# A change to a kernel

A Trainium2 kernel in raw Bass. Each change is traced through the code before it is run; then its result is given, and at the end why.

## The inputs

The reference program's inputs, by name, type and shape:

~~~text
x: float32 [16, 112, 256]
ctx_1024: float32 [16, 375, 256]
L0_xattn_Wq: float32 [256, 256]
L0_xattn_bq: float32 [256]
L0_xattn_Wk: float32 [256, 256]
L0_xattn_bk: float32 [256]
L0_xattn_Wv: float32 [256, 256]
L0_xattn_bv: float32 [256]
L0_ffn_w_router: float32 [256, 8]
L0_ffn_w_gating: float32 [256, 8]
L0_ffn_w_gate: float32 [8, 256, 1024]
L0_ffn_w_up: float32 [8, 256, 1024]
L0_ffn_w_down: float32 [8, 1024, 256]
~~~

## The kernel

This version passes the check below. Parts that the changes do not touch are left out, as marked.

~~~python
import concourse.bass as bass
from concourse import mybir
from contextlib import ExitStack
def xattn_ffn_kernel(nc, x, ctx, wq, bq, wk, bk, wv, bv, w_router, w_gating, w_gate, w_up, w_down, out):
    fp32, fp32r = mybir.dt.float32, mybir.dt.float32r
    ALU, ACT, AX = mybir.AluOpType, mybir.ActivationFunctionType, mybir.AxisListType
    B, TQ, D = x.shape
    TK = ctx.shape[1]
    E, _, F = w_gate.shape
    P = 128
    DK = D // P
    KT = 3
    KP = TK // KT
    SK = TK + TK % 2
    PAIRS = B // 2
    TP = 2 * TQ
    T = B * TQ
    CH = 4
    TC = T // CH
    BC = B // CH
# ... lines 21 to 27 left out
    SCALE = float(D) ** -0.5
    EPS = 1e-5
    TEMP = 0.1
    DMA = 16
    x_v = x.rearrange("b q d -> q b d")
    out_v = out.rearrange("b q d -> q b d")
    ctx_v = ctx.rearrange("(n two) (p t) d -> n p two (t d)", two=2, t=KT)
# ... lines 35 to 37 left out
    cw_dram = nc.dram_tensor("cw_dram", (E, T), fp32).ap()
    es = ExitStack()
    with es:
        def sb(name, shape, dt=fp32):
            return es.enter_context(nc.sbuf_tensor(name, shape, dt))
        def sem(name):
            return es.enter_context(nc.semaphore(name))
        def at_least(engine, semaphore, count):
            if not isinstance(count, int) or count > 0:
                engine.wait_ge(semaphore, count)
        ident = sb("ident", [P, P])
        ones = sb("ones", [P, TQ])
        eps_c = sb("eps_c", [TQ, B])
        power_c = sb("power_c", [TQ, B])
        zero_c = sb("zero_c", [TQ, B])
        b_raw = sb("b_raw", [P, 2, DK])
# ... lines 54 to 61 stand in the diff
        wv_hi = sb("wv_hi", [P, DK, D], fp32r)
        wv_lo = sb("wv_lo", [P, DK, D], fp32r)
        wr_raw = sb("wr_raw", [P, DK, 2 * E])
        wr_hi = sb("wr_hi", [P, DK, 2 * E], fp32r)
        wr_lo = sb("wr_lo", [P, DK, 2 * E], fp32r)
        xs = sb("xs", [TQ, B, D])
        h_in_hi = sb("h_in_hi", [P, DK, T], fp32r)
        h_in_lo = sb("h_in_lo", [P, DK, T], fp32r)
        w_raw = sb("w_raw", [P, 3, DK * FH])
        w_hi = sb("w_hi", [P, HALVES, 3, DK * FH], fp32r)
        w_lo = sb("w_lo", [P, HALVES, 3, DK * FH], fp32r)
        cn_hi, cn_lo = [w[0:KP, HALVES - 1, :, :].rearrange("p a n -> p (a n)")[:, 0:4 * KT * D]
# ... lines 74 to 76 left out
        ctx_nat = sb("ctx_nat", [KP, 2, KT * D])
        xt_hi = sb("xt_hi", [P, DK, TP], fp32r)
        xt_lo = sb("xt_lo", [P, DK, TP], fp32r)
        q_hi = sb("q_hi", [P, DK, TP], fp32r)
        q_lo = sb("q_lo", [P, DK, TP], fp32r)
        at_hi = sb("at_hi", [P, DK, TP], fp32r)
        at_lo = sb("at_lo", [P, DK, TP], fp32r)
        pt_hi = sb("pt_hi", [KP, 2, KT, TQ], fp32r)
        pt_lo = sb("pt_lo", [KP, 2, KT, TQ], fp32r)
        st_hi = sb("st_hi", [P, DK, TP], fp32r)
        st_lo = sb("st_lo", [P, DK, TP], fp32r)
        bn1 = sb("bn1", [TQ, B, 6])
        mv1 = sb("mv1", [TQ, B, 2])
        bn2 = sb("bn2", [TQ, 2, 6])
        mv2 = sb("mv2", [TQ, 2, 2])
        var1, rstd1, shift1, bias1 = (sb(n, [TQ, B]) for n in ("var1", "rstd1", "shift1", "bias1"))
        var2, rstd2, shift2, bias2 = (sb(n, [TQ, 2]) for n in ("var2", "rstd2", "shift2", "bias2"))
        q_bk = sb("q_bk", [TQ, 2])
        top = sb("top", [TQ, 2])
        top_all = sb("top_all", [TQ, 2])
        neg_top = sb("neg_top", [TQ, 2])
        mass = sb("mass", [TQ, 2])
# ... lines 99 to 104 stand in the diff
        cw_sum = sb("cw_sum", [TQ, B])
        cw_t = sb("cw_t", [TQ, E, B])
        cw_rows = sb("cw_rows", [P, TQ])
        cw_all = sb("cw_all", [P, T])
        acc = sb("acc", [P, DK, T])
        acc_f = acc[:, :, :].rearrange("p k t -> p (k t)")
        ctx_raw = acc_f[0:KP, 0:2 * KT * D].rearrange("p (b n) -> p b n", b=2)
        at0 = 2 * KT * D
        xn = acc_f[0:TQ, at0:at0 + 2 * D].rearrange("p (b n) -> p b n", b=2)
        at0 += 2 * D
        probs = acc_f[0:TQ, at0:at0 + 2 * TK].rearrange("p (b n) -> p b n", b=2)
        at0 += 2 * TK
# ... lines 117 to 122 stand in the diff
        hs_f = hs[:, :, :, :].rearrange("p a s t -> p (a s t)")
        wt = [hs_f[:, i * DK * D:(i + 1) * DK * D].rearrange("p (k n) -> p k n", k=DK) for i in range(4)]
        wqt_hi, wqt_lo, wkt_hi, wkt_lo = wt
        act = sb("act", [P, 2, TC])
        hid = sb("hid", [P, 2, TC])
        wqk_raw = [w.rearrange("p s t -> p (s t)")[:, 0:DK * D].rearrange("p (k n) -> p k n", k=DK) for w in (act[:, :, :], hid[:, :, :])]
# ... lines 129 to 135 stand in the diff
        ps_a = ps[0:TQ, 6, :].rearrange("p (b n) -> p b n", b=2)
        ps_at = ps[:, 6, 0:DK * TP].rearrange("p (k t) -> p k t", k=DK)
        ps_o = ps[0:TQ, 6, :].rearrange("p (b n) -> p b n", b=2)
# ... lines 139 to 160 stand in the diff
        at_ready, o_ready, x2t_ready, logits_ready = sem("at_ready"), sem("o_ready"), sem("x2t_ready"), sem("logits_ready")
        xt_hi_done, ct_hi_done, q_hi_done, probs_done = sem("xt_hi_done"), sem("ct_hi_done"), sem("q_hi_done"), sem("probs_done")
        pt_hi_done, mix_done, at_hi_done, st_hi_done = sem("pt_hi_done"), sem("mix_done"), sem("at_hi_done"), sem("st_hi_done")
        xt_lo_done, ct_lo_done, q_lo_done, pt_lo_done = sem("xt_lo_done"), sem("ct_lo_done"), sem("q_lo_done"), sem("pt_lo_done")
        at_lo_done, st_lo_done = sem("at_lo_done"), sem("st_lo_done")
        stats1_done, xn_done = sem("stats1_done"), sem("xn_done")
        stats2_done, xn2_done = sem("stats2_done"), sem("xn2_done")
        top_done, top_all_done, neg_top_done, mass_inverted = sem("top_done"), sem("top_all_done"), sem("neg_top_done"), sem("mass_inverted")
        x1_done, logits_done = sem("x1_done"), sem("logits_done")
        norm_step, bias1_done, bias2_done = sem("norm_step"), sem("bias1_done"), sem("bias2_done")
        bv_added, cn_hi_done, cn_lo_done = sem("bv_added"), sem("cn_hi_done"), sem("cn_lo_done")
        ctx_in, nat_in, h_in_done = sem("ctx_in"), sem("nat_in"), sem("h_in_done")
        cw_step, lg_exp, cw_ready, cw_rows_ready, cw_rows_done, cw_stored = (
            sem(n) for n in ("cw_step", "lg_exp", "cw_ready", "cw_rows_ready", "cw_rows_done", "cw_stored"))
        cw_in = [sem(f"cw_in{c}") for c in range(CH)]
        w_in, w_hi_done, w_done = sem("w_in"), sem("w_hi_done"), sem("w_done")
        gate_ready, up_ready, down_ready = sem("gate_ready"), sem("up_ready"), sem("down_ready")
        act_done, hid_done, hid_hi_done, hid_lo_done = sem("act_done"), sem("hid_done"), sem("hid_hi_done"), sem("hid_lo_done")
        part_done, acc_done = sem("part_done"), sem("acc_done")
        y_ready, y_done, stored = sem("y_ready"), sem("y_done"), sem("stored")
        def inside(p):
            return not isinstance(p, int) or 0 <= p < PAIRS
        def three(w_high, w_low, m_high, m_low):
            return [(w_high, m_high), (w_high, m_low), (w_low, m_high)]
        def accumulate(dst, passes, first=True, last=True):
            for i, (w, m) in enumerate(passes):
                ins = nc.tensor.matmul(dst, w, m, start=first and i == 0, stop=last and i == len(passes) - 1)
            return ins
        def low(dst, src, high):
            return nc.vector.tensor_tensor(dst, src, high.bitcast(fp32), ALU.subtract)
        def half_weights(parts, half):
            gate = parts[:, half, 0, :].rearrange("p (k f) -> p k f", k=DK)
            up = parts[:, half, 1, :].rearrange("p (k f) -> p k f", k=DK)
            down = parts[:, half, 2, :].rearrange("p (t d) -> p t d", t=FT)
            return gate, up, down
        pieces = [(i, slice(j * 512, (j + 1) * 512)) for i in range(3) for j in range(DK * FH // 512)]
# ... lines 197 to 217 stand in the diff
            def load_nat(p):
                sp.wait_ge(cn_lo_done, 2 * p)
                sp.dma_start(ctx_nat[:], ctx_v[p]).then_inc(nat_in, DMA)
            def keep_input(p):
                sp.wait_ge(st_hi_done, p + 1)
                sp.wait_ge(st_lo_done, p + 1)
                sp.dma_start(h_in_hi[:, :, bass.ds(p * TP, TP)].bitcast(fp32), st_hi[:, :, :].bitcast(fp32)).then_inc(h_in_done, DMA)
                sp.dma_start(h_in_lo[:, :, bass.ds(p * TP, TP)].bitcast(fp32), st_lo[:, :, :].bitcast(fp32)).then_inc(h_in_done, DMA)
            def load_weights(e, half):
                at_least(sp, w_done, 2 * e + half)
                for i, v in enumerate((gate_v, up_v)):
                    sp.dma_start(w_raw[:, i, :].rearrange("p (k f) -> p k f", k=DK), v[e, half]).then_inc(w_in, DMA)
                sp.dma_start(w_raw[:, 2, :].rearrange("p (t d) -> p t d", t=FT), down_v[e, half]).then_inc(w_in, DMA)
# ... lines 231 to 238 stand in the diff
            load_nat(2)
            with sp.Fori(2, PAIRS - 2) as p:
                load_ctx(p + 2)
                load_nat(p + 1)
                keep_input(p - 2)
            load_nat(PAIRS - 1)
            load_weights(0, 1)
            for p in range(PAIRS - 4, PAIRS):
                keep_input(p)
            sp.wait_ge(cw_rows_done, 1)
            sp.dma_start(cw_dram.rearrange("e (b t) -> (e b) t", t=TQ), cw_rows[:, :]).then_inc(cw_stored, DMA)
            sp.wait_ge(cw_stored, DMA)
            for c in range(CH):
                load_cw(0, c)
            with sp.Fori(0, E - 1) as e:
                load_weights(e + 1, 0)
                load_weights(e + 1, 1)
                for c in range(CH):
                    sp.wait_ge(part_done, 2 * CH * e + CH + c + 1)
                    load_cw(e + 1, c)
            for c in range(CH):
                sp.wait_ge(y_done, c + 1)
                sp.dma_start(out_v[:, c * BC:(c + 1) * BC, :], xs[:, c * BC:(c + 1) * BC, :]).then_inc(stored, DMA)
            sp.wait_ge(stored, DMA * CH)
        @block.gpsimd
        def _(pool):
            nc.gpsimd.memset(ident[:], 0.0).then_inc(zeros_set, 1)
# ... lines 266 to 272 left out
            pool.wait_ge(zeros_set, 1)
            nc.gpsimd.affine_select(out=ident[:], in_=ident[:], compare_op=ALU.not_equal, fill=1.0, base=0,
                                    pattern=[[-1, P]], channel_multiplier=1).then_inc(consts_set, 1)
            pool.wait_ge(consts_set, 1)
            def norm_terms(mv, var, root, shift, bias, n, steps, done):
                nc.gpsimd.tensor_tensor(var, mv[:, :, 1], eps_c[:, 0:n], ALU.add).then_inc(norm_step, 1)
                pool.wait_ge(norm_step, steps + 1)
                nc.gpsimd.tensor_tensor(root, var, power_c[:, 0:n], ALU.pow).then_inc(norm_step, 1)
                pool.wait_ge(norm_step, steps + 2)
                nc.gpsimd.tensor_tensor(shift, mv[:, :, 0], root, ALU.mult).then_inc(norm_step, 1)
                pool.wait_ge(norm_step, steps + 3)
# ... lines 284 to 290 stand in the diff
                    nc.gpsimd.tensor_tensor(cn_lo[:, bass.ds(p % 2, 1), b, :, :], ctx_nat[:, b, :].rearrange("p (s t d) -> p s t d", s=1, t=KT),
                                            cn_hi[:, bass.ds(p % 2, 1), b, :, :].bitcast(fp32), ALU.subtract).then_inc(cn_lo_done, 1)
            def add_bv(p):
                pool.wait_ge(xn_done, p + 1)
                for b in range(2):
                    rows = xs[:, bass.ds(2 * p + b, 1), :]
                    ins = nc.gpsimd.tensor_tensor(rows, rows, bv_all[:, None, :], ALU.add)
                ins.then_inc(bv_added, 1)
            def low_weights(e, half):
                n = 2 * e + half
                pool.wait_ge(w_hi_done, n + 1)
                for i, s in pieces:
                    ins = nc.gpsimd.tensor_tensor(w_lo[:, half, i, s], w_raw[:, i, s], w_hi[:, half, i, s].bitcast(fp32), ALU.subtract)
                ins.then_inc(w_done, 1)
            def pair(p):
                if inside(p - 2):
                    norm2_terms(p - 2)
                if inside(p + 1):
# ... lines 309 to 315 stand in the diff
            pool.wait_ge(bv_in, DMA)
            add_bv(0)
            pair(0)
            low_weights(0, 0)
            pair(1)
            with pool.Fori(2, PAIRS - 2) as p:
                pair(p)
            for p in range(PAIRS - 2, PAIRS + 2):
                pair(p)
            def add_part(k, c):
# ... lines 326 to 328 left out
                nc.gpsimd.tensor_tensor(a, a, part[:, c % 2, :, :], ALU.add).then_inc(acc_done, 1)
# ... lines 330 to 341 left out
            with pool.Fori(1, E - 1) as e:
                expert(e)
            expert(E - 1, last=True)
        @block.scalar
        def _(sc):
            def norm1(p):
                for b in range(2):
                    i = bass.ds(2 * p + b, 1)
                    ins = nc.scalar.activation(xn[:, b, :], xs[:, i, :], ACT.Identity, bias=bias1[:, i], scale=rstd1[:, i])
                ins.then_inc(xn_done, 1)
            def norm2(p):
                sc.wait_ge(bias2_done, p + 1)
                for b in range(2):
                    ins = nc.scalar.activation(xn2[:, b, :], xs[:, bass.ds(2 * p + b, 1), :], ACT.Identity,
                                               bias=bias2[:, b:b + 1], scale=rstd2[:, b:b + 1])
                ins.then_inc(xn2_done, 1)
            def xt_high(p):
                sc.wait_ge(xt_ready, p + 1)
                nc.scalar.copy(xt_hi[:], ps_x).then_inc(xt_hi_done, 1)
            def ct_high(p, b):
                sc.wait_ge(ct_ready, 2 * p + b + 1)
                nc.scalar.copy(ct_hi[:, b, :, 0:TK], ps_c).then_inc(ct_hi_done, 1)
            def q_high(p):
                sc.wait_ge(q_ready, p + 1)
                for j in range(DK):
                    ins = nc.scalar.activation(q_hi[:, j, :], ps_x[:, j, :], ACT.Identity, bias=qbias[:, j:j + 1])
                ins.then_inc(q_hi_done, 1)
            def exponentials(p):
                sc.wait_ge(neg_top_done, p + 1)
                for b in range(2):
                    nc.scalar.activation(probs[:, b, :], ps_s[b][:, 0:TK], ACT.Exp, bias=neg_top[:, b:b + 1],
                                         accum_out=mass[:, b:b + 1]).then_inc(probs_done, 1)
            def pt_high(p, b):
                sc.wait_ge(pt_ready, 2 * p + b + 1)
                nc.scalar.copy(pt_hi[:, b, :, :], ps_p[b]).then_inc(pt_hi_done, 1)
            def normalise(p):
                sc.wait_ge(mix_ready, p + 1)
                sc.wait_ge(mass_inverted, p + 1)
# ... lines 380 to 382 left out
            def at_high(p):
                sc.wait_ge(at_ready, p + 1)
                nc.scalar.copy(at_hi[:], ps_at).then_inc(at_hi_done, 1)
            def st_high(p):
                sc.wait_ge(x2t_ready, p + 1)
                at_least(sc, h_in_done, 2 * DMA * p)
                nc.scalar.copy(st_hi[:], ps_x2).then_inc(st_hi_done, 1)
            def cn_high(p):
                sc.wait_ge(nat_in, DMA * (p + 1))
                at_least(sc, mix_ready, p - 1)
                for b in range(2):
                    nc.scalar.copy(cn_hi[:, bass.ds(p % 2, 1), b, :, :],
                                   ctx_nat[:, b, :].rearrange("p (s t d) -> p s t d", s=1, t=KT)).then_inc(cn_hi_done, 1)
            def high_weights(e, half, some=pieces):
                n = 2 * e + half
                sc.wait_ge(w_in, 3 * DMA * (n + 1))
                at_least(sc, down_ready, CH * (n - 1))
# ... lines 400 to 403 left out
            def activate(e, s):
                n = STEPS * e + s
                sc.wait_ge(gate_ready, n + 1)
                at_least(sc, hid_done, n - 1)
                nc.scalar.activation(act[:, s % 2, :], ps_g[s % 2], ACT.Silu).then_inc(act_done, 1)
                sc.wait_ge(hid_done, n + 1)
                nc.scalar.copy(hs[:, 0, s % HS, :], hid[:, s % 2, :]).then_inc(hid_hi_done, 1)
            for i, hi in enumerate((wqt_hi, wkt_hi)):
                sc.wait_ge(wt_ready, i + 1)
                nc.scalar.copy(hi, ps_wt[i]).then_inc(wt_hi_done, 1)
            sc.wait_ge(bias1_done, 1)
            norm1(0)
            sc.wait_ge(m_ready, 1)
            nc.scalar.mul(m_hi[:], ps_m, SCALE).then_inc(m_hi_done, 1)
            xt_high(0)
            ct_high(0, 0)
            ct_high(0, 1)
# ... lines 421 to 426 stand in the diff
            sc.wait_ge(router_in, 2 * DMA)
            nc.scalar.copy(wr_hi[:], wr_raw[:]).then_inc(wv_hi_done, 1)
            def pair(p):
                if inside(p - 1):
                    pt_high(p - 1, 0)
                    pt_high(p - 1, 1)
                if inside(p + 1):
                    xt_high(p + 1)
                if inside(p):
                    cn_high(p)
# ... lines 437 to 450 left out
                if inside(p - 2):
                    st_high(p - 2)
                if not inside(p + 1):
                    activate(0, 0)
                if not inside(p - 1):
                    high_weights(0, 0, pieces[3:])
                if inside(p + 1):
                    q_high(p + 1)
                if not inside(p + 1):
                    activate(0, 1)
# ... lines 461 to 469 stand in the diff
                pair(p)
            last_pair = PAIRS - 1
            pt_high(last_pair, 0)
            pt_high(last_pair, 1)
            activate(0, 2)
            norm2(last_pair - 1)
            normalise(last_pair)
            at_high(last_pair)
            st_high(last_pair - 1)
            activate(0, 3)
# ... lines 480 to 484 left out
            sc.wait_ge(cw_step, 2)
            lgv = lg[:, :, :].rearrange("p (b two) e -> p b two e", two=2)
# ... lines 487 to 495 left out
                    activate(e, s)
            expert(0, first=True)
            with sc.Fori(1, E - 1) as e:
                expert(e)
            expert(E - 1, last=True)
        @block.vector
        def _(ve):
            def stats1(first, end):
                for b in range(first, end):
                    nc.vector.bn_stats(bn1[:, b, :], xs[:, b, :])
# ... lines 506 to 513 stand in the diff
            def ct_low(p, b):
                ve.wait_ge(ct_hi_done, 2 * p + b + 1)
# ... lines 516 to 532 stand in the diff
                nc.vector.scalar_tensor_tensor(neg_top[:], q_bk[:], c0[:, 0:1], top_all[:], ALU.add, ALU.subtract).then_inc(neg_top_done, 1)
            def pt_low(p, b):
                ve.wait_ge(pt_hi_done, 2 * p + b + 1)
                low(pt_lo[:, b, :, :], ps_p[b], pt_hi[:, b, :, :]).then_inc(pt_lo_done, 1)
            def invert_mass(p):
                ve.wait_ge(probs_done, 2 * p + 2)
                nc.vector.reciprocal(inv_mass[:], mass[:]).then_inc(mass_inverted, 1)
            def at_low(p):
                ve.wait_ge(at_hi_done, p + 1)
                low(at_lo[:], ps_at, at_hi[:]).then_inc(at_lo_done, 1)
            def st_low(p):
                ve.wait_ge(st_hi_done, p + 1)
                low(st_lo[:], ps_x2, st_hi[:]).then_inc(st_lo_done, 1)
            def residual1(p):
                ve.wait_ge(o_ready, p + 1)
                ve.wait_ge(bv_added, p + 1)
                rows = xs[:, bass.ds(2 * p, 2), :]
                nc.vector.tensor_tensor(rows, rows, ps_o, ALU.add).then_inc(x1_done, 1)
            def stats2(p):
                nc.vector.drain()
                for b in range(2):
                    ins = nc.vector.bn_stats(bn2[:, b, :], xs[:, bass.ds(2 * p + b, 1), :])
                nc.vector.drain()
                for b in range(2):
                    ins = nc.vector.bn_aggr(mv2[:, b, :], bn2[:, b, :])
                ins.then_inc(stats2_done, 1)
            def keep_logits(p):
                ve.wait_ge(logits_ready, p + 1)
                nc.vector.tensor_copy(logits[:, bass.ds(2 * p, 2), :], ps_l).then_inc(logits_done, 1)
            def hidden(e, s):
                n = STEPS * e + s
                ve.wait_ge(act_done, n + 1)
                ve.wait_ge(up_ready, n + 1)
                at_least(ve, hid_hi_done, n - 1)
# ... lines 567 to 603 stand in the diff
            def pair(p):
                if inside(p - 1):
                    invert_mass(p - 1)
                    pt_low(p - 1, 0)
                    pt_low(p - 1, 1)
                if inside(p + 1):
                    xt_low(p + 1)
                if inside(p):
# ... lines 612 to 617 stand in the diff
                if inside(p - 2):
                    st_low(p - 2)
                if not inside(p + 1):
                    hidden(0, 0)
                if inside(p + 1):
                    q_low(p + 1)
                if inside(p - 1):
                    residual1(p - 1)
                    stats2(p - 1)
                if not inside(p + 1):
                    hidden(0, 1)
# ... lines 629 to 634 stand in the diff
            for p in range(PAIRS - 2, PAIRS):
                pair(p)
            last_pair = PAIRS - 1
            invert_mass(last_pair)
            pt_low(last_pair, 0)
            pt_low(last_pair, 1)
            hidden(0, 2)
            at_low(last_pair)
            st_low(last_pair - 1)
            hidden(0, 3)
            residual1(last_pair)
# ... lines 646 to 651 left out
            lv = logits[:, :, :].rearrange("p b (two e) -> p (b two) e", two=2)
            ve.wait_ge(logits_done, PAIRS)
            nc.vector.tensor_reduce(lg_top[:], lv, AX.X, ALU.max).then_inc(cw_step, 1)
            ve.wait_ge(cw_step, 1)
            nc.vector.tensor_tensor(lg[:], lv, lg_top[:, :, None].broadcast_to((TQ, 2 * B, E)), ALU.subtract).then_inc(cw_step, 1)
            hidden(0, 6)
            ve.wait_ge(lg_exp, 1)
            nc.vector.tensor_reduce(lg_sum[:], lg[:], AX.X, ALU.add).then_inc(cw_step, 1)
# ... lines 660 to 662 left out
            nc.vector.tensor_tensor(lg[:], lg[:], lg_top[:, :, None].broadcast_to((TQ, 2 * B, E)), ALU.mult).then_inc(cw_step, 1)
            ve.wait_ge(cw_step, 5)
            lgv = lg[:, :, :].rearrange("p (b two) e -> p b two e", two=2)
            nc.vector.tensor_tensor(cw[:], lgv[:, :, 0, :], lgv[:, :, 1, :], ALU.mult).then_inc(cw_step, 1)
            ve.wait_ge(cw_step, 6)
            nc.vector.tensor_reduce(cw_sum[:], cw[:], AX.X, ALU.add).then_inc(cw_step, 1)
            ve.wait_ge(cw_step, 7)
            nc.vector.tensor_scalar(cw_sum[:], cw_sum[:], 1e-9, None, ALU.add).then_inc(cw_step, 1)
            ve.wait_ge(cw_step, 8)
            nc.vector.reciprocal(lg_sum[:, 0:B], cw_sum[:]).then_inc(cw_step, 1)
            ve.wait_ge(cw_step, 9)
            nc.vector.tensor_tensor(cw_t[:, :, :].rearrange("p e b -> p b e"), cw[:],
                                    lg_sum[:, 0:B, None].broadcast_to((TQ, B, E)), ALU.mult).then_inc(cw_ready, 1)
# ... lines 676 to 678 left out
            def expert(e, first=False, last=False):
                for s in range(EARLY if first else 0, STEPS + (LAG if last else 0)):
# ... lines 681 to 683 left out
                    if turn is not None:
# ... lines 685 to 687 left out
                        ve.wait_ge(cw_in[c], DMA * ((e if i >= 0 else e - 1) + 1))
# ... lines 689 to 691 left out
                        dst = acc[:, :, c * TC:(c + 1) * TC] if fresh else part[:, c % 2, :, :]
                        nc.vector.tensor_tensor(dst, ps_d[c % 2], cw_all[:, None, c * TC:(c + 1) * TC].broadcast_to((P, DK, TC)),
                                                ALU.mult).then_inc(part_done, 1)
                        if last and i == 2 * CH - 1:
# ... lines 696 to 698 left out
                            nc.vector.tensor_tensor(a, a, part[:, c % 2, :, :], ALU.add).then_inc(acc_done, 1)
                    if last and s >= STEPS // 2 + 2 * FT and s % FT == 0:
                        residual2((s - STEPS // 2) // FT - 2)
            def residual2(c):
                ve.wait_ge(y_ready, c + 1)
                rows = xs[:, c * BC:(c + 1) * BC, :].rearrange("p (k b) d -> p k (b d)", k=DK)
                nc.vector.tensor_tensor(rows, rows, ps_y[c % 2], ALU.add).then_inc(y_done, 1)
            expert(0, first=True)
            with ve.Fori(1, E - 1) as e:
                expert(e)
            expert(E - 1, last=True)
            residual2(CH - 1)
        @block.tensor
        def _(pe):
            def transpose_norm(p):
                pe.wait_ge(xn_done, p + 1)
                at_least(pe, q_lo_done, p)
                for b in range(2):
                    for k in range(DK):
                        ins = nc.tensor.transpose(ps_x[:, k, b * TQ:(b + 1) * TQ], xn[:, b, k * P:(k + 1) * P], ident[0:TQ, 0:TQ])
                ins.then_inc(xt_ready, 1)
            def transpose_ctx(p, b):
                pe.wait_ge(ctx_in, DMA * (p + 1))
                at_least(pe, ct_lo_done, 2 * p + b)
                for k in range(DK):
                    for t in range(KT):
                        at = t * D + k * P
                        ins = nc.tensor.transpose(ps_c[:, k, t * KP:(t + 1) * KP], ctx_raw[:, b, at:at + P], ident[0:KP, 0:KP])
                ins.then_inc(ct_ready, 1)
            def queries(p):
# ... lines 729 to 739 stand in the diff
                    pe.wait_ge(q_lo_done, p + 1)
                pe.wait_ge(ct_lo_done, 2 * p + b + 1)
                rows = slice(b * TQ, (b + 1) * TQ)
                accumulate(ps_s[b], [t for k in range(DK) for t in
                                     three(q_hi[:, k, rows], q_lo[:, k, rows], ct_hi[:, b, k, :], ct_lo[:, b, k, :])]).then_inc(scores_ready, 1)
            def transpose_probs(p, b):
                pe.wait_ge(probs_done, 2 * p + b + 1)
                if b == 1:
                    at_least(pe, x1_done, p)
                for t in range(KT):
                    ins = nc.tensor.transpose(ps_p[b][:, t, :], probs[:, b, t * KP:(t + 1) * KP], ident[0:TQ, 0:TQ])
                ins.then_inc(pt_ready, 1)
            def mix_ctx(p):
                pe.wait_ge(pt_lo_done, 2 * p + 2)
                pe.wait_ge(cn_lo_done, 2 * p + 2)
                for b in range(2):
                    ins = accumulate(ps_a[:, b, :], [x for t in range(KT) for x in
                                                     three(pt_hi[:, b, t, :], pt_lo[:, b, t, :], cn_hi[:, p % 2, b, t, :], cn_lo[:, p % 2, b, t, :])])
# ... lines 758 to 764 left out
            def values(p):
                pe.wait_ge(at_lo_done, p + 1)
                for b in range(2):
                    rows = slice(b * TQ, (b + 1) * TQ)
                    ins = accumulate(ps_o[:, b, :], [t for k in range(DK) for t in
                                                     three(at_hi[:, k, rows], at_lo[:, k, rows], wv_hi[:, k, :], wv_lo[:, k, :])])
                ins.then_inc(o_ready, 1)
            def transpose_norm2(p):
                pe.wait_ge(xn2_done, p + 1)
                at_least(pe, logits_done, p)
                for b in range(2):
                    for k in range(DK):
                        ins = nc.tensor.transpose(ps_x2[:, k, b * TQ:(b + 1) * TQ], xn2[:, b, k * P:(k + 1) * P], ident[0:TQ, 0:TQ])
                ins.then_inc(x2t_ready, 1)
            def route(p):
                pe.wait_ge(st_lo_done, p + 1)
                for b in range(2):
                    rows = slice(b * TQ, (b + 1) * TQ)
# ... lines 783 to 795 stand in the diff
                ins = accumulate(ps_m[:, it, :], [t for et in range(DK) for t in
                                                  three(wqt_hi[:, et, cols], wqt_lo[:, et, cols], wkt_hi[:, et, :], wkt_lo[:, et, :])])
            ins.then_inc(m_ready, 1)
# ... lines 799 to 812 stand in the diff
                    transpose_probs(p - 1, 0)
                    transpose_probs(p - 1, 1)
                if inside(p + 1):
                    transpose_norm(p + 1)
                if inside(p):
                    scores(p, 0)
                if inside(p + 1):
                    transpose_ctx(p + 1, 0)
                if inside(p):
                    scores(p, 1)
# ... lines 823 to 841 left out
            def gate_up(e, s, first=False):
                n = STEPS * e + s
                half, c, f = s // (CH * FT), s // FT % CH, s % FT
                gate_hi, up_hi, _ = half_weights(w_hi, half)
                gate_lo, up_lo, _ = half_weights(w_lo, half)
                cols, toks = slice(f * P, (f + 1) * P), slice(c * TC, (c + 1) * TC)
                if s % (CH * FT) == 0:
                    pe.wait_ge(w_done, 2 * e + half + 1)
                if first and half == 0 and f == 0:
                    pe.wait_ge(h_in_done, 2 * DMA * PAIRS // CH * (c + 1))
                at_least(pe, act_done, n - 1)
                accumulate(ps_g[s % 2], [t for k in range(DK) for t in
                                         three(gate_hi[:, k, cols], gate_lo[:, k, cols], h_in_hi[:, k, toks], h_in_lo[:, k, toks])]
# ... lines 855 to 858 left out
                accumulate(ps_u[s % 2], [t for k in range(DK) for t in
                                         three(up_hi[:, k, cols], up_lo[:, k, cols], h_in_hi[:, k, toks], h_in_lo[:, k, toks])]
                           ).then_inc(up_ready, 1)
            def down(e, i, last=False):
                half, c, f, slot = i // (CH * FT) % HALVES, i // FT % CH, i % FT, i % HS
                _, _, down_hi = half_weights(w_hi, half)
                _, _, down_lo = half_weights(w_lo, half)
# ... lines 866 to 870 left out
                for d in range(DK):
                    cols = slice(d * P, (d + 1) * P)
                    ins = accumulate(ps_d[c % 2][:, d, :],
                                     three(down_hi[:, f, cols], down_lo[:, f, cols], hs[:, 0, slot, :], hs[:, 1, slot, :]),
# ... lines 875 to 877 left out
            def sum_rows(c):
                pe.wait_ge(acc_done, 2 * CH * E - 2 * CH + c + 1)
                for j in range(BC):
                    b, bank, at = c * BC + j, j * D // 512, j * D % 512
# ... lines 882 to 925 left out
            with pe.Fori(1, E - 1) as e:
                expert(e)
            expert(E - 1, last=True)
# ... lines 929 to 942 left out
    shape = tuple(inputs['x'].shape)
# ... lines 944 to 946 left out
~~~

## The check

Each version is built for the chip and then run in the instruction-level simulator with its race detector on. The run must end, and the outputs must be finite and agree with the reference within bounds. A version can fail by a data race, a semaphore race, a deadlock, NaN or inf, wrong values, a read of memory that it has not written, or a refusal by the build. The simulator fills memory that was never written with NaN and refuses most reads of bytes that still belong to an earlier tile.

## Change 1, to the kernel above

~~~diff
--- before.py
+++ after.py
@@ -54,8 +54,9 @@
         b_split = sb("b_split", [P, 2, DK, 2], fp32r)
         bqk_prod = sb("bqk_prod", [P, DK])
         qbias = sb("qbias", [P, DK])
-        vb_sum = sb("vb_sum", [P, 2 * DK])
-        v_split = sb("v_split", [P, DK, 2], fp32r)
+        vb_sum = sb("vb_sum", [P, DK])
+        v_row = sb("v_row", [TQ, D])
+        bk_cols = sb("bk_cols", [P, DK, 2, TQ], fp32r)
         c0 = sb("c0", [TQ, 1])
         m_hi = sb("m_hi", [P, DK, D], fp32r)
         m_lo = sb("m_lo", [P, DK, D], fp32r)
@@ -99,6 +100,7 @@
         inv_mass = sb("inv_mass", [TQ, 2])
         logits = sb("logits", [TQ, B, 2 * E])
         lg = sb("lg", [TQ, B * 2, E])
+        lg_f = lg[:, :, :].rearrange("p b e -> p (b e)")
         lg_top = sb("lg_top", [TQ, B * 2])
         lg_sum = sb("lg_sum", [TQ, B * 2])
         cw = sb("cw", [TQ, B, E])
@@ -117,6 +119,7 @@
         mix = acc_f[0:TQ, at0:at0 + 2 * D].rearrange("p (b n) -> p b n", b=2)
         part = sb("part", [P, 2, DK, TC])
         part_f = part[:, :, :, :].rearrange("p s k t -> p (s k t)")
+        q_prod = part_f[0:TQ, 5 * D:7 * D].rearrange("p (b n) -> p b n", b=2)
         xn2 = part_f[0:TQ, 0:2 * D].rearrange("p (b n) -> p b n", b=2)
         bv_all = part_f[0:TQ, 2 * D:3 * D]
         hs = sb("hs", [P, 2, HS, TC], fp32r)
@@ -129,7 +132,6 @@
         wv_raw = part_f[:, 3 * D:(3 + DK) * D].rearrange("p (k n) -> p k n", k=DK)
         ps = es.enter_context(nc.psum_tensor("ps", [P, 8, 512], fp32))
         ps_x = ps[:, 0, 0:DK * TP].rearrange("p (k t) -> p k t", k=DK)
-        ps_qb = ps[0:TQ, 0, DK * TP:DK * TP + 4].rearrange("p (b n) -> p b n", b=2)
         ps_c = ps[:, 1:3, 0:TK]
         ps_s = [ps[0:TQ, 3 + b, 0:SK] for b in range(2)]
         ps_p = [ps[0:KP, 5 + b, 0:KT * TQ].rearrange("p (t q) -> p t q", t=KT) for b in range(2)]
@@ -139,22 +141,24 @@
         ps_x2 = ps[:, 7, 0:DK * TP].rearrange("p (k t) -> p k t", k=DK)
         ps_l = ps[0:TQ, 7, DK * TP:DK * TP + 4 * E].rearrange("p (b n) -> p b n", b=2)
         ps_wt = [ps[:, 5 + i, :].rearrange("p (k n) -> p k n", k=DK) for i in range(2)]
+        ps_idle = ps[0:TQ, 7, 0:2 * E * B]
         ps_m = ps[:, 3, :].rearrange("p (k n) -> p k n", k=DK)
-        ps_b = ps[:, 4, 0:4 * DK].rearrange("p (a two) -> p a two", two=2)
-        ps_c0 = ps[0:TQ, 4, 4 * DK:4 * DK + 1]
+        ps_v = ps[0:TQ, 4, 0:D]
+        ps_b = ps[:, 4, D:D + 2 * DK].rearrange("p (a two) -> p a two", two=2)
+        ps_c0 = ps[0:TQ, 4, D + 2 * DK:D + 2 * DK + 1]
         ps_g = [ps[:, i, 0:TC] for i in range(2)]
         ps_u = [ps[:, 2 + i, 0:TC] for i in range(2)]
         ps_d = [ps[:, 4 + 2 * i:6 + 2 * i, 0:TC] for i in range(2)]
         ps_cw = ps[:, 2, 0:TQ]
         ps_y = [ps[0:TQ, 4 + 2 * i:6 + 2 * i, :] for i in range(2)]
-        x_first, x_second, x_rest = sem("x_first"), sem("x_second"), sem("x_rest")
-        weights_in, biases_in, router_in = sem("weights_in"), sem("biases_in"), sem("router_in")
+        x_parts = [sem(f"x_part{i}") for i in range(4)]
+        weights_in, biases_in, router_in = [sem("wq_in"), sem("wk_in")], sem("biases_in"), sem("router_in")
         wv_in, bv_in = sem("wv_in"), sem("bv_in")
-        zeros_set, consts_set = sem("zeros_set"), sem("consts_set")
+        zeros_set, consts_set, lg_cleared = sem("zeros_set"), sem("consts_set"), sem("lg_cleared")
         wt_ready, wt_hi_done, wt_lo_done = sem("wt_ready"), sem("wt_hi_done"), sem("wt_lo_done")
         m_ready, m_hi_done, m_lo_done = sem("m_ready"), sem("m_hi_done"), sem("m_lo_done")
-        b_hi_done, b_split_done, vb_ready, vb_summed, v_hi_done, vb_done = (
-            sem(n) for n in ("b_hi_done", "b_split_done", "vb_ready", "vb_summed", "v_hi_done", "vb_done"))
+        b_hi_done, b_split_done, vb_ready, vb_summed, vb_done, q_bk_done = (
+            sem(n) for n in ("b_hi_done", "b_split_done", "vb_ready", "vb_summed", "vb_done", "q_bk_done"))
         wv_hi_done, wv_lo_done = sem("wv_hi_done"), sem("wv_lo_done")
         xt_ready, ct_ready, q_ready = sem("xt_ready"), sem("ct_ready"), sem("q_ready")
         scores_ready, pt_ready, mix_ready = sem("scores_ready"), sem("pt_ready"), sem("mix_ready")
@@ -197,21 +201,20 @@
         block = es.enter_context(nc.Block())
         @block.sync
         def _(sp):
-            for src, dst in ((wq, wqk_raw[0]), (wk, wqk_raw[1])):
-                sp.dma_start(dst, src.rearrange("(k p) n -> p k n", p=P)).then_inc(weights_in, DMA)
-            sp.dma_start(xs[:, 0:2, :], x_v[:, 0:2, :]).then_inc(x_first, DMA)
+            for i, src in enumerate((wq, wk)):
+                sp.dma_start(wqk_raw[i], src.rearrange("(k p) n -> p k n", p=P)).then_inc(weights_in[i], DMA)
+            sp.dma_start(xs[:, 0:2, :], x_v[:, 0:2, :]).then_inc(x_parts[0], DMA)
             with nc.allow_non_contiguous_dma("a few short rows"):
                 for i, src in enumerate((bq, bk)):
                     sp.dma_start(b_raw[:, i, :], src.rearrange("(k p) -> p k", p=P)).then_inc(biases_in, DMA)
             sp.dma_start(ctx_raw, ctx_v[0]).then_inc(ctx_in, DMA)
-            sp.dma_start(xs[:, 2:4, :], x_v[:, 2:4, :]).then_inc(x_second, DMA)
-            sp.dma_start(ctx_nat[:], ctx_v[0]).then_inc(nat_in, DMA)
-            sp.dma_start(xs[:, 4:B, :], x_v[:, 4:B, :]).then_inc(x_rest, DMA)
+            sp.dma_start(xs[:, 2:4, :], x_v[:, 2:4, :]).then_inc(x_parts[1], DMA)
             sp.dma_start(bv_all, bv[None, :].broadcast_to((TQ, D))).then_inc(bv_in, DMA)
             sp.dma_start(wv_raw, wv.rearrange("(k p) n -> p k n", p=P)).then_inc(wv_in, DMA)
             with nc.allow_non_contiguous_dma("a few short rows"):
                 for i, src in enumerate((w_router, w_gating)):
                     sp.dma_start(wr_raw[:, :, i * E:(i + 1) * E], src.rearrange("(k p) n -> p k n", p=P)).then_inc(router_in, DMA)
+            sp.dma_start(xs[:, 4:8, :], x_v[:, 4:8, :]).then_inc(x_parts[2], DMA)
             def load_ctx(p):
                 sp.wait_ge(ct_ready, 2 * p)
                 sp.dma_start(ctx_raw, ctx_v[p]).then_inc(ctx_in, DMA)
@@ -231,8 +234,10 @@
             def load_cw(e, c):
                 sp.dma_start(cw_all[:, c * TC:(c + 1) * TC],
                              cw_dram[e, c * TC:(c + 1) * TC][None, :].broadcast_to((P, TC))).then_inc(cw_in[c], DMA)
+            load_ctx(1)
+            sp.dma_start(ctx_nat[:], ctx_v[0]).then_inc(nat_in, DMA)
+            sp.dma_start(xs[:, 8:B, :], x_v[:, 8:B, :]).then_inc(x_parts[3], DMA)
             load_weights(0, 0)
-            load_ctx(1)
             load_ctx(2)
             load_nat(1)
             load_ctx(3)
@@ -284,7 +289,7 @@
                 nc.gpsimd.tensor_tensor(bias, zero_c[:, 0:n], shift, ALU.subtract).then_inc(done, 1)
             def norm2_terms(p):
                 pool.wait_ge(stats2_done, p + 1)
-                norm_terms(mv2[:], var2[:], rstd2[:], shift2[:], bias2[:], 2, 3 * (p + 3), bias2_done)
+                norm_terms(mv2[:], var2[:], rstd2[:], shift2[:], bias2[:], 2, 3 * (p + 4), bias2_done)
             def low_ctx(p):
                 for b in range(2):
                     pool.wait_ge(cn_hi_done, 2 * p + b + 1)
@@ -309,7 +314,7 @@
                     add_bv(p + 1)
                 if inside(p):
                     low_ctx(p)
-            for i, rows in enumerate((slice(0, 2), slice(2, 4), slice(4, B))):
+            for i, rows in enumerate((slice(0, 2), slice(2, 4), slice(4, 8), slice(8, B))):
                 pool.wait_ge(stats1_done, i + 1)
                 norm_terms(mv1[:, rows], var1[:, rows], rstd1[:, rows], shift1[:, rows], bias1[:, rows],
                            rows.stop - rows.start, 3 * i, bias1_done)
@@ -421,6 +426,7 @@
             sc.wait_ge(vb_done, 1)
             q_high(0)
             sc.wait_ge(bias1_done, 2)
+            sc.wait_ge(q_bk_done, 1)
             norm1(1)
             sc.wait_ge(wv_in, DMA)
             nc.scalar.copy(wv_hi[:], wv_raw).then_inc(wv_hi_done, 1)
@@ -461,9 +467,11 @@
                 if inside(p + 2):
                     if isinstance(p, int):
                         sc.wait_ge(bias1_done, 3)
+                    sc.wait_ge(q_bk_done, p + 2)
                     norm1(p + 2)
             pair(0)
             pair(1)
+            sc.wait_ge(bias1_done, 4)
             with sc.Fori(2, PAIRS - 2) as p:
                 pair(p)
             for p in range(PAIRS - 2, PAIRS):
@@ -506,8 +514,7 @@
                 nc.vector.drain()
                 for b in range(first, end):
                     ins = nc.vector.bn_aggr(mv1[:, b, :], bn1[:, b, :])
-                if end in (2, 4, B):
-                    ins.then_inc(stats1_done, 1)
+                ins.then_inc(stats1_done, 1)
             def xt_low(p):
                 ve.wait_ge(xt_hi_done, p + 1)
                 low(xt_lo[:], ps_x, xt_hi[:]).then_inc(xt_lo_done, 1)
@@ -516,17 +523,21 @@
                 low(ct_lo[:, b, :, 0:TK], ps_c, ct_hi[:, b, :, 0:TK]).then_inc(ct_lo_done, 1)
             def q_low(p):
                 ve.wait_ge(q_hi_done, p + 1)
-                nc.vector.tensor_reduce(q_bk[:], ps_qb, AX.X, ALU.add)
                 for j in range(DK):
                     ins = nc.vector.scalar_tensor_tensor(q_lo[:, j, :], ps_x[:, j, :], qbias[:, j:j + 1],
                                                          q_hi[:, j, :].bitcast(fp32), ALU.add, ALU.subtract)
                 ins.then_inc(q_lo_done, 1)
+            def times_bk(p):
+                for b in range(2):
+                    ins = nc.vector.tensor_tensor_reduce(q_prod[:, b, :], xn[:, b, :], v_row[:], 1.0, 0.0, ALU.mult, ALU.add,
+                                                         accum_out=q_bk[:, b:b + 1])
+                ins.then_inc(q_bk_done, 1)
             def maxima(p):
                 for b in range(2):
                     ve.wait_ge(scores_ready, 2 * p + b + 1)
                     ins = nc.vector.tensor_reduce(top[:, b:b + 1], ps_s[b][:, 0:TK], AX.X, ALU.max)
                 ins.then_inc(top_done, 1)
-                ve.wait_ge(q_lo_done, p + 1)
+                ve.wait_ge(q_bk_done, p + 1)
                 ve.wait_ge(top_done, p + 1)
                 nc.vector.scalar_tensor_tensor(top_all[:], q_bk[:], c0[:, 0:1], top[:], ALU.add, ALU.add).then_inc(top_all_done, 1)
                 ve.wait_ge(top_all_done, p + 1)
@@ -567,37 +578,36 @@
                 nc.vector.tensor_tensor(hid[:, s % 2, :], act[:, s % 2, :], ps_u[s % 2], ALU.mult).then_inc(hid_done, 1)
                 ve.wait_ge(hid_hi_done, n + 1)
                 low(hs[:, 1, s % HS, :], hid[:, s % 2, :], hs[:, 0, s % HS, :]).then_inc(hid_lo_done, 1)
-            ve.wait_ge(x_first, DMA)
+            nc.vector.memset(lg_f, 0.0).then_inc(lg_cleared, 1)
+            ve.wait_ge(x_parts[0], DMA)
             stats1(0, 2)
             ve.wait_ge(biases_in, 2 * DMA)
             nc.vector.tensor_copy(b_split[:, :, :, 0], b_raw[:])
             nc.vector.tensor_tensor(bqk_prod[:], b_raw[:, 0, :], b_raw[:, 1, :], ALU.mult).then_inc(b_hi_done, 1)
             ve.wait_ge(b_hi_done, 1)
-            low(b_split[:, :, :, 1], b_raw[:], b_split[:, :, :, 0]).then_inc(b_split_done, 1)
+            low(b_split[:, :, :, 1], b_raw[:], b_split[:, :, :, 0]).then_inc(b_hi_done, 1)
             for i, (hi, lo) in enumerate(((wqt_hi, wqt_lo), (wkt_hi, wkt_lo))):
                 ve.wait_ge(wt_hi_done, i + 1)
                 low(lo, ps_wt[i], hi).then_inc(wt_lo_done, 1)
-            ve.wait_ge(x_second, DMA)
-            stats1(2, 4)
+            ve.wait_ge(b_hi_done, 2)
+            nc.vector.tensor_copy(bk_cols[:, :, :, :], b_split[:, 1, :, :, None].bitcast(fp32).broadcast_to((P, DK, 2, TQ))).then_inc(b_split_done, 1)
             ve.wait_ge(m_hi_done, 1)
             nc.vector.scalar_tensor_tensor(m_lo[:], ps_m, SCALE, m_hi[:].bitcast(fp32), ALU.mult, ALU.subtract).then_inc(m_lo_done, 1)
             xt_low(0)
             ct_low(0, 0)
-            ve.wait_ge(x_rest, DMA)
-            stats1(4, 9)
             ve.wait_ge(vb_ready, 1)
+            nc.vector.tensor_reduce(vb_sum[:], ps_b, AX.X, ALU.add).then_inc(vb_summed, 1)
+            nc.vector.tensor_scalar(v_row[:], ps_v, SCALE, None, ALU.mult).then_inc(vb_summed, 1)
             nc.vector.tensor_scalar(c0[:], ps_c0, SCALE, None, ALU.mult)
-            nc.vector.tensor_reduce(vb_sum[:], ps_b, AX.X, ALU.add).then_inc(vb_summed, 1)
-            ve.wait_ge(vb_summed, 1)
-            nc.vector.tensor_scalar(qbias[:], vb_sum[:, 0:DK], SCALE, None, ALU.mult)
-            nc.vector.tensor_scalar(v_split[:, :, 0], vb_sum[:, DK:2 * DK], SCALE, None, ALU.mult).then_inc(v_hi_done, 1)
-            ve.wait_ge(v_hi_done, 1)
-            nc.vector.scalar_tensor_tensor(v_split[:, :, 1], vb_sum[:, DK:2 * DK], SCALE, v_split[:, :, 0].bitcast(fp32),
-                                           ALU.mult, ALU.subtract).then_inc(vb_done, 1)
+            ve.wait_ge(vb_summed, 2)
+            nc.vector.tensor_scalar(qbias[:], vb_sum[:], SCALE, None, ALU.mult).then_inc(vb_done, 1)
             ct_low(0, 1)
-            stats1(9, 13)
+            ve.wait_ge(x_parts[1], DMA)
+            stats1(2, 4)
+            times_bk(0)
             q_low(0)
-            stats1(13, B)
+            ve.wait_ge(x_parts[2], DMA)
+            stats1(4, 8)
             ve.wait_ge(wv_hi_done, 2)
             low(wv_lo[:], wv_raw, wv_hi[:]).then_inc(wv_lo_done, 1)
             low(wr_lo[:], wr_raw[:], wr_hi[:]).then_inc(wv_lo_done, 1)
@@ -612,6 +622,7 @@
                     maxima(p)
                 if inside(p + 1):
                     ct_low(p + 1, 0)
+                    times_bk(p + 1)
                     ct_low(p + 1, 1)
                 if inside(p - 1):
                     at_low(p - 1)
@@ -629,6 +640,8 @@
                 if inside(p - 2):
                     keep_logits(p - 2)
             pair(0)
+            ve.wait_ge(x_parts[3], DMA)
+            stats1(8, B)
             pair(1)
             with ve.Fori(2, PAIRS - 2) as p:
                 pair(p)
@@ -729,11 +742,8 @@
                 pe.wait_ge(xt_lo_done, p + 1)
                 for j in range(DK):
                     cols = slice(j * P, (j + 1) * P)
-                    accumulate(ps_x[:, j, :], [t for k in range(DK) for t in
-                                               three(m_hi[:, k, cols], m_lo[:, k, cols], xt_hi[:, k, :], xt_lo[:, k, :])])
-                for b in range(2):
-                    rows = slice(b * TQ, (b + 1) * TQ)
-                    ins = accumulate(ps_qb[:, b, :], [(xt[:, k, rows], v_split[:, k, :]) for k in range(DK) for xt in (xt_hi, xt_lo)])
+                    ins = accumulate(ps_x[:, j, :], [t for k in range(DK) for t in
+                                                     three(m_hi[:, k, cols], m_lo[:, k, cols], xt_hi[:, k, :], xt_lo[:, k, :])])
                 ins.then_inc(q_ready, 1)
             def scores(p, b):
                 if b == 0:
@@ -783,13 +793,19 @@
                     ins = accumulate(ps_l[:, b, :], [t for k in range(DK) for t in
                                                      three(st_hi[:, k, rows], st_lo[:, k, rows], wr_hi[:, k, :], wr_lo[:, k, :])])
                 ins.then_inc(logits_ready, 1)
+            def keep_busy(n):
+                for _ in range(n):
+                    nc.tensor.matmul(ps_idle, lg_f[:, 0:TQ], lg_f, start=True, stop=True)
+            pe.wait_ge(lg_cleared, 1)
+            keep_busy(3)
             pe.wait_ge(consts_set, 1)
-            pe.wait_ge(weights_in, 2 * DMA)
             for i in range(2):
+                pe.wait_ge(weights_in[i], DMA)
                 for et in range(DK):
                     for k in range(DK):
                         ins = nc.tensor.transpose(ps_wt[i][:, et, k * P:(k + 1) * P], wqk_raw[i][:, k, et * P:(et + 1) * P], ident[:])
                 ins.then_inc(wt_ready, 1)
+            keep_busy(2)
             pe.wait_ge(wt_lo_done, 2)
             for it in range(DK):
                 cols = slice(it * P, (it + 1) * P)
@@ -799,14 +815,14 @@
             transpose_norm(0)
             transpose_ctx(0, 0)
             pe.wait_ge(b_split_done, 1)
-            for i, ws in enumerate(((wkt_hi, wkt_lo), (wqt_hi, wqt_lo))):
-                for j in range(DK):
-                    cols = slice(j * P, (j + 1) * P)
-                    accumulate(ps_b[:, i * DK + j, :], [(w[:, et, cols], b_split[:, i, et, :]) for et in range(DK) for w in ws])
+            accumulate(ps_v, [t for et in range(DK) for t in
+                              three(bk_cols[:, et, 0, :], bk_cols[:, et, 1, :], wqt_hi[:, et, :], wqt_lo[:, et, :])])
+            for j in range(DK):
+                cols = slice(j * P, (j + 1) * P)
+                accumulate(ps_b[:, j, :], [(w[:, et, cols], b_split[:, 0, et, :]) for et in range(DK) for w in (wkt_hi, wkt_lo)])
             accumulate(ps_c0, [(ones[:], bqk_prod[:, et:et + 1]) for et in range(DK)]).then_inc(vb_ready, 1)
             transpose_ctx(0, 1)
             pe.wait_ge(m_lo_done, 1)
-            pe.wait_ge(vb_done, 1)
             queries(0)
             def pair(p):
                 if inside(p - 1):
~~~

### Trace

1. Hunks in order.
- SBUF: `vb_sum` shrinks to [P, DK]; `v_split` goes; new `v_row` [TQ, D], `bk_cols` [P, DK, 2, TQ] fp32r.
- View `lg_f` of `lg`; view `q_prod` = `part_f[0:TQ, 5*D:7*D]`.
- PSUM: `ps_qb` goes; `ps_idle` in bank 7; bank 4 holds `ps_v` [0:D], `ps_b`, `ps_c0`.
- Semaphores: `x_parts[0..3]`, split `weights_in`, new `lg_cleared`, `q_bk_done`; `v_hi_done` goes.
- Sync: x in four parts; `ctx_nat` load 0 moves behind `load_ctx(1)`.
- Pool: four `norm_terms` groups, offset `3 * (p + 4)`.
- Scalar: waits on `q_bk_done` before `norm1`, and `bias1_done` 4.
- Vector: `stats1` always increments; `times_bk` writes `q_bk`; `maxima` waits on `q_bk_done`; prologue reordered.
- Tensor: `queries` loses the `ps_qb` matmuls; `keep_busy`; `ps_v` group; `pe.wait_ge(vb_done, 1)` removed.

2. Shapes. `ps_wt` fills a bank, so DK*D = 512, D = 256, DK = 2. `ps_c = ps[:, 1:3, ...]` agrees with DK = 2. `wv_raw` covers `part_f` 3D..5D, so `q_prod` at 5D..7D = 1280..1792 lies beyond `xn2`, `bv_all` and `wv_raw`. `part_f` holds 4*TC values, with TC near 512 or below; the fit is not confirmed here. Bank 4 uses 256 + 4 + 1 = 261 columns of 512. `cw_rows` [P, TQ] holds E*B rows, so E*B = 128 and `ps_idle` has 256 columns, matching `lg_f`.

3. Does `q_prod` clash with `part`? `part` is written in the expert phase, after all pair work on Vector in program order and behind several `drain()` calls. Repeated `times_bk` writes to `q_prod` have `stats2` drains between them from pair 1 on. Between `times_bk(0)` and `times_bk(1)` Vector waits on `q_bk_done` 1 in `maxima(0)`. `times_bk(1)` in pair(0) is followed by the drain in `stats1(8, B)`.

4. Stats and Pool counts. `stats1` runs (0,2), (2,4), (4,8), (8,B), giving `stats1_done` 1..4; Pool waits i+1 for four groups and uses steps 0, 3, 6, 9, ending at 12. `norm2_terms(0)` starts at 3*4 = 12, which agrees. `x_parts[i]` each has one DMA and one wait.

5. Deadlock through the late fourth group? Pool waits for `stats1_done` 4 before `add_bv(0)`, `pair(0)` and `low_weights(0, 0)`. Vector reaches `stats1(8, B)` after pair(0): `xt_low(1)`, `maxima(0)`, `ct_low(1, 0)`, `times_bk(1)`, `ct_low(1, 1)`, `q_low(1)`. These need `norm1(1)` (`bias1_done` 2, `q_bk_done` 1), both available. `residual1(p - 1)` is skipped at p = 0, so `bv_added` is not needed. Tensor pair(0) skips p-1 work such as `mix_ctx`. Sync: `load_ctx(1)` waits `ct_ready` 2, given in the Tensor prologue, then `x_parts[3]` is issued. The printed lines show no cycle. `hidden(0, 0)` runs only when p+1 is outside, at the end.

6. Scalar waits. Pair(0): `q_bk_done` 2 comes from `times_bk(1)` in Vector pair(0), after `ct_low(1, 0)`; `ct_high` in the left-out lines presumably precedes `q_high(p + 1)`, as in the prologue, and `norm1(p + 2)` is last. `norm1(2)`, `norm1(3)` read rows 4..7 under `bias1_done` 3; the loop from p = 2 reads rows 8 on under `bias1_done` 4. Closed.

7. `xn` read by `times_bk(p + 1)`. Writer `norm1(p + 1)` is ordered through `xn_done`, `transpose_norm`, `xt_ready`, `xt_high`, `xt_hi_done`, which `xt_low(p + 1)` waits on earlier. The overwrite by `norm1(p + 2)` waits `q_bk_done` p+2. For p+1 = PAIRS-1 no later `norm1` follows. `add_bv` touches `xs`, not `xn`.

8. `v_row`. Written with `.then_inc(vb_summed, 1)`, and `ve.wait_ge(vb_summed, 2)` precedes `times_bk(0)`. Both increments come from Vector and the wait is for the total.

9. `q_bk` overwrite. `maxima(p)` ends with the `neg_top` instruction reading `q_bk`, incrementing `neg_top_done`. Then, after `ct_low(p + 1, 0)`, `times_bk(p + 1)` writes `q_bk` on the same engine with no wait on `neg_top_done` on Vector. Is there an indirect order? `ct_low(p + 1, 0)` waits `ct_hi_done` 2p+3. Scalar's `exponentials(p)` waits `neg_top_done`; whether `ct_high(p + 1, 0)` follows it is in lines 437 to 450, left out. The old writer in `q_low(p + 1)` was covered by `q_hi_done`, after `exponentials`. The Trainium skill (PSUM — Partial Sum Buffer) gives the Vector queue as strict FIFO, so a later write behind an earlier read is in order on the chip; the question stays partly open for the detector.

10. `c0`. `nc.vector.tensor_scalar(c0[:], ps_c0, ...)` has no increment and now follows the two `vb_summed` instructions. Its first read is `maxima(0)`, after the drains in `stats1(2, 4)` and `stats1(4, 8)`. Closed for SBUF.

11. Bank 4 on the PSUM side. The `c0` instruction reads bank 4; `scores(0, 1)` later writes `ps_s[1]` = bank 4, columns 0..SK, over columns 0..261 if SK is near 300 or more. It waits `ct_lo_done` 2, incremented by `ct_low(0, 1)`, issued after `c0` on Vector; `scores(0, 0)` also waits `q_lo_done` 1, which follows a drain. Closed.

12. Accumulation groups in bank 4. `ps_v`, each `ps_b[:, j, :]` and `ps_c0` run start to stop one after another; a later start clears bits only, so finished sums survive. Vector reads after `vb_ready`.

13. `bk_cols`. `b_hi_done` reaches 1 after the copy and product, 2 after `low`; `ve.wait_ge(b_hi_done, 2)` precedes the broadcast copy, and `b_split_done` gates Tensor. Copying an already rounded hi or lo into fp32r keeps it. The value: v_row[q, n] = SCALE * sum_e bk[e] * wq[n, e], the same vector as the old `v_split`, and `q_bk` = xn · v. `ps_b` uses `wkt` with bq as before. Values agree.

14. Removed `pe.wait_ge(vb_done, 1)`. `queries` no longer reads `v_split`; it writes bank 0, guarded by `xt_lo_done`. `qbias` is read by Scalar under `vb_done` and by `q_low(0)` after a drain and `q_hi_done`.

15. `keep_busy`. Reads `lg_f` after `lg_cleared`; writes bank 7, quadrants of 0:TQ. The next bank 7 writer is Tensor's own `transpose_norm2`; matmuls complete in program order per the Trainium skill (TensorE: Matmul & The Clock Gate). `lg` is later overwritten by Vector after `logits_done`, which chains from later Tensor increments. fp32 operands in a matmul are already used by `ps_c0`; N = 256 fits a bank.

16. Legality of `tensor_tensor_reduce` with `accum_out`: both inputs start at partition 0 in SBUF. The Trainium skill does not say how the builder treats this call. SBUF growth is 1 KiB plus DK*2*TQ*4 bytes; the total cannot be formed.

17. Weighing. No certain fault appears. The riskiest new access is the `accum_out` write to `q_bk` behind the read in `maxima`, closed by Vector queue order and probably by `ct_hi_done`; next come SBUF space and the new instruction. The forecast is a pass with moderate confidence.

Verdict before the run: it passes the check (chance of passing: 62 in 100).

### Result

The version failed with a data race.

~~~text
RaceCondition: Single-core race (core 0)
WRITE(q_bk) without proper synchronization with prior op READ(q_bk) which is DVE instruction #44, but this WRITE is only synchronized with DVE instructions through #43.
Prior Instruction I-1529 : DVE TensorScalarPtr wait:S[top_all_done]>=1 out=[dt.float32@neg_top_set:[[2, 112], [1, 2]]] in=[dt.float32@q_bk_set:[[2, 112], [1, 2]], dt.float32@c0_set:[[1, 112], [1, 1]], dt.float32@top_all_set:[[2, 112], [1, 2]]] op0=AluOpType.add reverse0=False op1=AluOpType.subtract reverse1=False apply_transpose=False is_tensor_scalar_addr=False is_scalar_tensor_tensor=True is_tensor_tensor_scan=False negate_second_output=False  update:S[neg_top_done]++1
Current Instruction I-1532 : DVE TENSOR_TENSOR_REDUCE out=[dt.float32@part_set+1280:[[1792, 112], [1, 256]], dt.float32@q_bk_set:[[2, 112], [1, 1]]] in=[dt.float32@acc_set+1536:[[3584, 112], [1, 256]], dt.float32@v_row_set:[[256, 112], [1, 256]], 0, 1] isa_opcode=174 verify=True op_name=TENSOR_TENSOR_REDUCE rd1_en=True subdim=0 shape=CustomDveShape.TTSS imm2=0.0 row=1 perf_max=0 stateful=False 
~~~

## Trying a fix

Step 9 found this: I-1529, DVE #44, in `maxima(0)` reads `q_bk`, and I-1532 in `times_bk(1)` rewrites it with DVE order known only through #43. FIFO start order is not completion. `times_bk(p)` needs `neg_top_done` at p, which covers every caller at once.

~~~diff
--- before.py
+++ after.py
@@ -529,4 +529,5 @@
                 ins.then_inc(q_lo_done, 1)
             def times_bk(p):
+                at_least(ve, neg_top_done, p)
                 for b in range(2):
                     ins = nc.vector.tensor_tensor_reduce(q_prod[:, b, :], xn[:, b, :], v_row[:], 1.0, 0.0, ALU.mult, ALU.add,
~~~

Before `times_bk(p)` with p above 0, `maxima(p - 1)` has already issued the instruction that brings `neg_top_done` to p, so the wait orders the write after the read and cannot deadlock. At p = 0 it is skipped. `q_prod` reuse is already ordered by the `q_bk_done` wait in `maxima`. No space is added. The remaining risk is a later fault that the first one hid, in the left-out lines or the expert phase. Chance of passing: 87 in 100.

The patched version passed the check.

The pass confirms that this wait closes the reported pair and that no second fault stood behind it in the check; the patched version was not run on a chip. The patch cures the fault. It adds one wait, counted per pair. The same wait could stand before the call `times_bk(p + 1)` in Vector's `pair`.

## Why change 1 failed

The deciding rule, which the message bears out, is that a write needs an order after the completion of an earlier read of the same bytes, even when one engine does both. Queue order alone does not give it.

In the passing kernel the writer stood in `q_low`, behind `q_hi_done`. That likely carried `neg_top_done` through `exponentials(p)`, whose place on Scalar is left out.

Harm on the chip is not settled. The Trainium skill (VectorE: DVE Perf Modes) measures stale data for a same-engine read after a write, which is the opposite order. With `ct_low` in between, harm looks unlikely.

The trace in hindsight. Step 9 found the exact pair and noted "no wait on `neg_top_done` on Vector". It then leaned on FIFO: "a later write behind an earlier read is in order on the chip". Step 17 turned the open question into "closed by Vector queue order and probably by `ct_hi_done`".

The first support confuses the order of the queue with completion of the read. The second rested on Scalar lines that are left out.

The printed code gave it no backing. `ct_high` itself waits only on `ct_ready`. Tensor issues `transpose_ctx(p + 1, 0)` before `scores(p, 1)`, which `maxima(p)` needs, so nothing printed places `ct_hi_done` 2p+3 after `neg_top_done`. The message refutes the chain for p = 0: `ct_low(1, 0)` had already waited for `ct_hi_done` 3, and the write was still ordered only through #43. With no printed line closing the pair, a data race was the forecast to rank first.

The SBUF growth in step 16 leaves out the 24 bytes per partition that `vb_sum` and `v_split` give back, which changes nothing here. The fit left open in step 2 is confirmed by the message: rows of `part` hold 1792 values, and `q_prod` ends at 1792.

To carry over. When a change moves the writer of a reused buffer to another place on the same engine, find the printed wait or drain that covers the last reader's completion. Queue order and an unseen cross-engine chain do not close it.
